# A change to a kernel

A Trainium2 kernel in raw Bass. Each change is traced through the code before it is run; then its result is given, and at the end why.

## The inputs

From the reference program:

~~~python
kernel_name = 'mk_flamingo_gated_d4_seqx_r8_bd17b5'
~~~

The reference program's inputs, by name, type and shape:

~~~text
x: float32 [32, 128, 128]
ctx_1024: float32 [32, 77, 128]
mask_BxSxS2_if1: int32 [32, 128, 77]
g_xattn: float32 [4]
g_ffn: float32 [4]
L0_xattn_W: float32 [128, 256]
L0_xattn_b: float32 [128]
L0_ffn_w_gate: float32 [384, 128]
L0_ffn_w_up: float32 [384, 128]
L0_ffn_w_down: float32 [128, 384]
L1_xattn_in_proj_weight: float32 [384, 128]
L1_xattn_in_proj_bias: float32 [384]
L1_xattn_out_w: float32 [128, 128]
L1_xattn_out_b: float32 [128]
L1_ffn_Wp: float32 [128, 128]
L1_ffn_sim_matrix: float32 [8, 128]
L1_ffn_temperature: float32 []
L1_ffn_W1: float32 [8, 128, 512]
L1_ffn_b1: float32 [8, 512]
L1_ffn_W2: float32 [8, 512, 128]
L1_ffn_b2: float32 [8, 128]
L2_xattn_Wq: float32 [128, 128]
L2_xattn_Wkv: float32 [128, 256]
L2_xattn_Wproj: float32 [128, 128]
L2_xattn_q_gamma: float32 [8]
L2_xattn_k_gamma: float32 [8]
L2_ffn_W1: float32 [128, 512]
L2_ffn_b1: float32 [512]
L2_ffn_quantum_phases: float32 [512]
L2_ffn_quantum_weights_real: float32 [512]
L2_ffn_quantum_weights_imag: float32 [512]
L2_ffn_W2: float32 [512, 128]
L2_ffn_b2: float32 [128]
L3_xattn_Wq: float32 [128, 128]
L3_xattn_Wk: float32 [128, 128]
L3_xattn_Wv: float32 [128, 128]
L3_xattn_Wo: float32 [128, 128]
L3_xattn_bo: float32 [128]
L3_ffn_gate_w: float32 [16, 128]
L3_ffn_Wg: float32 [16, 512, 128]
L3_ffn_Wu: float32 [16, 512, 128]
L3_ffn_Wd: float32 [16, 128, 512]
L3_ffn_Sg: float32 [256, 128]
L3_ffn_Su: float32 [256, 128]
L3_ffn_Sd: float32 [128, 256]
~~~

## The kernel

This version passes the check below. Parts that the changes do not touch are left out, as marked.

~~~python
from contextlib import ExitStack
import concourse.bass as bass
from concourse import mybir
F32 = mybir.dt.float32
BF16 = mybir.dt.bfloat16
I32 = mybir.dt.int32
I16 = mybir.dt.int16
ALU = mybir.AluOpType
ACT = mybir.ActivationFunctionType
X = mybir.AxisListType.X
RMAX = bass.bass_isa.ReduceOp.max
P = 128
D = 128
NT = 32
KEYS = 77
HEADS = 16
HD = D // HEADS
GROUPS = 4
HG = HEADS // GROUPS
NTOK = NT * P
BLK = 512
NBLK = NTOK // BLK
TB = BLK // P
MAGIC = 12582912.0
# ... lines 25 to 34 left out
    def one(self, name):
        self.made.append(self.nc.alloc_semaphore(f"{self.stage}_{name}"))
        return self.made[-1]
# ... lines 38 to 49 left out
def constants(nc, t, d):
    with ExitStack() as ctx:
# ... lines 52 to 64 left out
        def _(pool):
            step = Chain(pool, pool_steps)
            step(pool.memset(t["ident"][:], 0.0))
            step(pool.affine_select(out=t["ident"][:], in_=t["ident"][:], compare_op=ALU.not_equal, fill=1.0,
                                    base=0, pattern=[[-1, P]], channel_multiplier=1))
# ... lines 70 to 72 left out
            step(pool.affine_select(out=t["headmask"][:], in_=t["headmask"][:], compare_op=ALU.is_ge, fill=0.0,
                                    base=0, pattern=[[-HD, HEADS]], channel_multiplier=1))
            step(pool.affine_select(out=t["headmask"][:], in_=t["headmask"][:], compare_op=ALU.is_ge, fill=0.0,
                                    base=HD - 1, pattern=[[HD, HEADS]], channel_multiplier=-1))
            step(pool.tensor_scalar(t["blockones"][:].rearrange("p (h d) -> p h d", d=HD),
                                    t["headmask"][:].unsqueeze(2).broadcast_to([P, HEADS, HD]),
                                    1.0 / HD, None, ALU.mult))
# ... lines 80 to 99 left out
    def __init__(self, nc, ctx, t, stage, s, dst, who, bank=0, ring=True, banks=2, chunks=CHUNKS, like=None, ready=False, rows=None):
        self.t, self.dst, self.who, self.bank, self.ring, self.banks = t, dst, who, bank, ring, banks
        self.at = [slice(sum(chunks[:c]), sum(chunks[:c + 1])) for c in range(len(chunks))]
# ... lines 103 to 107 left out
        self.rows, self.ranked = rows, s.one("ranked")
# ... lines 109 to 119 left out
        return next(c for c, at in enumerate(self.at) if at.stop >= (b + 1) * TB)
# ... lines 121 to 123 left out
        at = self.at[c]
# ... lines 125 to 132 left out
        at = self.at[c]
# ... lines 134 to 137 left out
        at = self.at[c]
# ... lines 139 to 171 left out
def concat_linear(nc, t, d):
    WB = 32
    NW = 9 * P // WB
    with ExitStack() as ctx:
        s = Sems(nc, ctx, "l0x")
        norm = Norm(nc, ctx, t, "l0x", s, two_blocks(t["stage"]), ("pool", "pool", "pool", "act"))
        loads, summed, mean_ready, mixed, mixed_kept, linear, residual = (
            s.one("loads"), s.one("summed"), s.one("mean_ready"), s.one("mixed"), s.one("mixed_kept"), s.one("linear"), s.one("residual"))
        mix_clear, weights, w_steps = s.one("mix_clear"), s.one("weights"), s.one("w_steps")
# ... lines 181 to 183 left out
        ps, w = t["ps"], t["wstat"]
# ... lines 185 to 279 left out
def norm_project(nc, t, d, layer, bias_qk=False, row_any=None):
    CH = 8
# ... lines 282 to 288 left out
        ps, w = t["ps"], t["wstat"]
# ... lines 290 to 369 left out
def attention(nc, t, d, layer, gate_at, bias_v=False, bias_out=False, masked=False):
    AHEAD = 4
    GK = HG * KEYS
    PIECES, L = 3, 103
    FROM = [(0, 0, 0, 77), (0, 77, 0, 26), (1, 0, 26, 51), (1, 51, 0, 52), (2, 0, 52, 25), (2, 25, 0, 77), (2, 102, 0, 1)]
    MV = 4
    with ExitStack() as ctx:
        s = Sems(nc, ctx, layer)
        loads, mask_step, v_here = s.one("loads"), s.one("mask_step"), s.two("v_here")
        kblk_ready, scored, maxed, shifted, exped, summed, recip, normed = (
# ... lines 380 to 386 left out
        ps, w = t["ps"], t["wstat"]
# ... lines 388 to 454 left out
        def _(pe):
            def score(n):
# ... lines 457 to 463 left out
                for g in range(GROUPS):
                    rows = slice(32 * g, 32 * g + 32)
# ... lines 466 to 468 left out
            def turn(n, c):
# ... lines 470 to 474 left out
                weights = prob[n % 4][:].rearrange("p h k -> p (h k)")
# ... lines 476 to 479 left out
            def weigh(n, c):
# ... lines 481 to 485 left out
                rows = min(L, GK - L * c)
# ... lines 487 to 515 left out
        def _(sc):
# ... lines 517 to 524 left out
            def keep_turned(n):
                if n >= 2:
                    sc.wait_ge(heads_made, n - 1)
                for c in range(PIECES):
                    if c == 2 and n >= 1:
                        keep_out(n - 1)
                    k, rows = PIECES * n + c, min(L, GK - L * c)
# ... lines 532 to 600 left out
def quantised_ffn(nc, t, d, gate_at, later):
# ... lines 602 to 604 left out
    W = C * BLK
# ... lines 606 to 608 left out
    with ExitStack() as ctx:
# ... lines 610 to 615 left out
        h_made, h_q, h_q_act, up_q, o_made, found, o_raised, o_ready, down_made, residual, magic_ready, reduced = (
            s.one(n) for n in ("h_made", "h_q", "h_q_act", "up_q", "o_made", "found", "o_raised", "o_ready", "down_made", "residual", "magic_ready", "reduced"))
        after = Norm(nc, ctx, t, "l0f_after", Sems(nc, ctx, "l0f_after"), two_blocks(t["stage"]), ("pool", "pool", "pool", "act"), bank=4, chunks=(TB,) * NBLK, like=norm)
        q_made, q_kept = s.one("q_made"), s.one("q_kept")
        ps, wraw, wT = t["ps"], t["l0f_wraw"], t["l0f_wT"]
        def sb(name, shape, dt=F32):
            return ctx.enter_context(nc.sbuf_tensor("l0f_" + name, shape, dt))
# ... lines 623 to 770 left out
        def _(sc):
# ... lines 772 to 783 left out
            def later_values(b):
                sc.wait_ge(vl_made, b + 1)
                sc.activation(vall[:, b * BLK:(b + 1) * BLK], ps[0:KEYS, 7, :], ACT.Copy).then_inc(vl_kept, 1)
            norm.root(sc, 0)
            norm.root(sc, 1)
            for b in range(3):
                sc.wait_ge(w_turned, b + 1)
                sc.activation(wT[:, b * C * P:(b + 1) * C * P], ps[:, 2 + b, 0:C * P], ACT.Copy).then_inc(w_kept, 1)
# ... lines 792 to 806 left out
            for j in range(NBLK):
                sc.activation(qu(j), at(up, j), ACT.Copy, scale=col(UP, 3)).then_inc(up_q, 1)
            sc.wait_ge(scales, 4)
            for j in range(NBLK - BY_ACT, NBLK):
                sc.activation(qg(j), at(gate, j), ACT.Copy, scale=col(H, 3)).then_inc(h_q_act, 1)
# ... lines 812 to 839 left out
        def _(pe):
# ... lines 841 to 851 left out
            def everywhere(k, n):
                pe.wait_ge(own_max, n)
                if n >= 2:
                    pe.wait_ge(found, n - 1)
# ... lines 856 to 873 left out
            pe.wait_ge(found, 4)
# ... lines 875 to 897 left out
            def query(b):
                pe.wait_ge(after.kept, b + 1)
                if b == 0:
                    pe.wait_ge(found, 5)
# ... lines 902 to 917 left out
def route_scores(nc, t, d, stage, E, norm):
    with ExitStack() as ctx:
        s = Sems(nc, ctx, stage + "r")
        rows = t["own_rows"]
# ... lines 922 to 926 left out
        ps, w = t["ps"], t["wstat"]
# ... lines 928 to 978 left out
        def _(sc):
            def squares(b):
                sc.wait_ge(made, b + 1)
                for i in range(TB):
                    n = b * TB + i
                    sc.activation(place(b, i)[:, 0:P], place(b, i)[:, 0:P], ACT.Square, accum_out=norms[:, n:n + 1]).then_inc(squared, 1)
# ... lines 985 to 1006 left out
        def _(pool):
            for b in range(NBLK):
                ln.centre(pool, "pool", b)
            pool.memset(t["reset"][:], 1.0).then_inc(reset_step, 1)
# ... lines 1011 to 1013 left out
        def _(v):
            step = Chain(v, steps)
            def take(b):
                v.wait_ge(made, b + 1)
                if norm:
                    v.wait_ge(squared, TB * (b + 1))
                src = ps[:, 2 + b % DEPTH * BANKS:2 + b % DEPTH * BANKS + BANKS, 0:PER * M].rearrange("p b (i m) -> p b i m", m=M)[:, :, :, M - E:M]
                dst = raw if norm else t["scores"]
                v.tensor_copy(dst[:, b * TB:(b + 1) * TB, :].rearrange("p (b i) e -> p b i e", b=BANKS), src).then_inc(out, 1)
# ... lines 1023 to 1062 left out
def top_two(nc, t, E, gate_at):
    with ExitStack() as ctx:
        s = Sems(nc, ctx, "top2")
        steps, rank_ready, shifted, exp_ready = s.one("steps"), s.one("rank_ready"), s.one("shifted"), s.one("exp_ready")
        def sb(name, shape):
            return ctx.enter_context(nc.sbuf_tensor("top2_" + name, shape, F32))
        rank, work, best = (sb(n, [P, NT, E]) for n in ("rank", "work", "best"))
        one, two = t["hots"]
        v1, v2, first, p1, p2 = (sb(n, [P, NT]) for n in ("v1", "v2", "first", "p1", "p2"))
        sc_ = t["scores"][:, :, 0:E]
        wide = lambda a: a[:].unsqueeze(2).broadcast_to([P, NT, E])
        block = ctx.enter_context(nc.Block())
        @block.gpsimd
        def _(pool):
            pool.iota(rank[:], pattern=[[0, NT], [-1, E]], base=E, channel_multiplier=0, allow_small_or_imprecise_dtypes=True).then_inc(rank_ready, 1)
        @block.vector
        def _(v):
            step = Chain(v, steps)
            def pick(a, top, hot):
                step(v.tensor_reduce(top[:], a, X, ALU.max))
                step(v.tensor_tensor(work[:], a, wide(top), ALU.is_equal))
                step(v.tensor_tensor(work[:], work[:], rank[:], ALU.mult))
                step(v.tensor_reduce(first[:], work[:], X, ALU.max))
                step(v.tensor_tensor(hot[:], rank[:], wide(first), ALU.is_equal))
# ... lines 1087 to 1090 left out
            v.tensor_tensor(p2[:], v2[:], v1[:], ALU.subtract).then_inc(shifted, 1)
# ... lines 1092 to 1095 left out
            step(v.tensor_tensor(t["sel"][:].rearrange("p e n -> p n e"), one[:], two[:], ALU.add))
            step(v.tensor_copy(t["share"][:, 0:NT], p1[:]))
            v.tensor_tensor(t["share"][:, NT:2 * NT], p2[:], p1[:], ALU.mult)
# ... lines 1099 to 1102 left out
def token_layer(nc, u, d, E, K, gate_at, out):
    STEPS, HIGH = 15, 8
    C = 2
    G = TB
    CH = NT
    NHI = G
    QE = 4
    CX = 4
    NUP = 2 * CX * P
    WIDTH = 3 * CX * P
    W, R, AHEAD = 3, 4, 4
    digit = [float(2 ** (28 - 2 * j)) for j in range(STEPS)]
    UNITS_A_STEP = 3
    assert P // E == HD
    with ExitStack() as ctx:
        s = Sems(nc, ctx, "topk")
# ... lines 1119 to 1127 stand in the diff
        loads, gate_made, up_made, gelu_ready, up_kept, h_ready, down_made, out_kept, added, x_stored, rows_stored = (
            s.one("loads"), s.one("gate_made"), s.one("up_made"), s.one("gelu_ready"), s.one("up_kept"), s.one("h_ready"), s.one("down_made"),
            s.one("out_kept"), s.one("added"), s.one("x_stored"), s.one("rows_stored"))
        wu_came, wd_came = ([s.one(f"{n}{p}") for p in range(W)] for n in ("wu_came", "wd_came"))
        row_came = [s.one(f"row_came{p}") for p in range(R)]
        taken, row_turned, row_kept, x_made, x_acted, x_ready, x_down, y_ready, y_added, pool_step = (
            s.one(n) for n in ("taken", "row_turned", "row_kept", "x_made", "x_acted", "x_ready", "x_down", "y_ready", "y_added", "pool_step"))
        def sb(name, shape, dt=F32):
            return ctx.enter_context(nc.sbuf_tensor("topk_" + name, shape, dt))
        def sbs(name, shape, n, dt=F32):
            return [sb(f"{name}{p}", shape, dt) for p in range(n)]
        score, reset, rows = sb("score", [P, E, NT]), u["reset"], u["own_rows"]
# ... lines 1140 to 1148 stand in the diff
        enough, fewer, sel, hi = sb("enough", [P, E]), sb("fewer", [P, E, NT]), sb("sel", [P, E, NT]), sb("hi", [P, E, NT])
        lo_16 = sb("lo_16", [P, E * NT], BF16)
        iota_lo, iota_hi, tile, token = sb("iota_lo", [P, P]), sb("iota_hi", [P, NHI]), sb("tile", [P, CH], BF16), sb("token", [P, 1])
# ... lines 1152 to 1155 left out
        ga, up_sb, shared = sbs("ga", [P, BLK], 2), sbs("up_sb", [P, BLK], 2), sbs("shared", [P, BLK], 2)
        h = [u["xc"][:, (4 + 2 * p) * BLK:(6 + 2 * p) * BLK].rearrange("p (c k) -> p c k", c=C) for p in range(2)]
        wu, wd = sbs("wu", [P, NUP], W), sbs("wd", [P, WIDTH - NUP], W)
# ... lines 1159 to 1165 stand in the diff
        raw = u["scores"][:, :, 0:E]
        flat = lambda a: a[:].rearrange("p e n -> p (e n)")
# ... lines 1168 to 1174 stand in the diff
        cols = lambda b: slice(b * BLK, (b + 1) * BLK)
        wide = dict(channel_multiplier=0, allow_small_or_imprecise_dtypes=True)
        N_CONSTS = 13
        def list_bank(e):
            return 5 if e < AHEAD and e % 2 else 7
# ... lines 1180 to 1190 stand in the diff
                    sp.wait_ge(x_made, CX * (g - W + 1))
                sp.dma_start(wu[p][:], d["l3f_W"][g, :, 0:NUP]).then_inc(wu_came[p], 16)
# ... lines 1193 to 1196 left out
        def _(pool):
            step = Chain(pool, consts)
            for k in range(3):
                step(pool.memset(cand[:, k:k + 1], (k + 1) * int(digit[0])))
                step(pool.memset(first_low[:, k:k + 1], (k + 1) * int(digit[HIGH])))
            step(pool.iota(ordinal[:], pattern=[[1, 3]], base=1, **wide))
            step(pool.tensor_copy(tri[:], u["tri"][:]))
            step(pool.tensor_copy(ones[:], u["ones"][:]))
            step(pool.iota(iota_lo[:], pattern=[[1, P]], base=0, **wide))
            step(pool.iota(iota_hi[:], pattern=[[1, NHI]], base=1, **wide))
            step(pool.iota(tile[:], pattern=[[1, CH]], base=0, **wide))
            step(pool.iota(token[:], pattern=[[0, 1]], base=1, channel_multiplier=1, allow_small_or_imprecise_dtypes=True))
# ... lines 1209 to 1217 left out
            for b in range(NBLK):
                for c in range(C):
                    multiply(b, c)
# ... lines 1221 to 1234 stand in the diff
                for i in range(TB):
                    pool.indirect_dma_start(out=xg[g % R][:, i, :], out_offset=None, in_=u["rows"], in_offset=spot(g, i)).then_inc(row_came[g % R], 16)
            def add_rows(g):
# ... lines 1238 to 1252 stand in the diff
                if g >= 1:
# ... lines 1254 to 1261 stand in the diff
            pool.wait_ge(y_added, 16 * TB * E)
        @block.scalar
        def _(sc):
            sc.wait_ge(shifted, 1)
            sc.activation(score[:], score[:], ACT.Exp).then_inc(exp_ready, 1)
# ... lines 1267 to 1271 left out
            def keep_up(b, c):
# ... lines 1273 to 1275 left out
                sc.activation(up_sb[c][:], ps[:, 5 + 2 * c, :], ACT.Copy).then_inc(up_kept, 1)
            def keep_out(b):
# ... lines 1278 to 1280 left out
                sc.activation(shared[b % 2][:], ps[:, 2 + b % 2, :], ACT.Copy, scale=gate).then_inc(out_kept, 1)
            for b in range(NBLK):
                for c in range(C):
                    gelu(b, c)
# ... lines 1285 to 1290 stand in the diff
            keep_out(NBLK - 1)
            def number(q):
                at = slice(q * QE * NT, (q + 1) * QE * NT)
                sc.wait_ge(hi_hot_ready, q + 1)
                sc.activation(hi_num[:, at, 0, :], hi_hot[:, at, :], ACT.Copy, scale=token[:]).then_inc(hi_token_ready, 1)
            def keep_rows(g):
                sc.wait_ge(row_turned, g + 1)
                if g >= 2:
                    sc.wait_ge(x_made, CX * (g - 1))
                sc.activation(xgT[g % 2][:], ps[:, 6, :], ACT.Copy).then_inc(row_kept, 1)
            def gelu_x(g, c):
                k = CX * g + c
# ... lines 1303 to 1306 left out
            number(0)
            keep_rows(0)
# ... lines 1309 to 1322 stand in the diff
                if b >= 1:
                    pe.wait_ge(up_kept if i else gelu_ready, C * (b - 1) + c + 1)
# ... lines 1325 to 1337 left out
            def unit(k):
# ... lines 1339 to 1341 left out
                elif 1 <= b <= NBLK and i in (2, 5):
# ... lines 1343 to 1346 left out
            pe.wait_ge(probs_ready, 1)
            segs = score[:].rearrange("p e (s i) -> p (e s) i", i=NT * E // P)
            for i in range(NT * E // P):
                ins = pe.transpose(ps[:, 3, i * P:(i + 1) * P], segs[:, :, i], ident[:])
            ins.then_inc(seg_turned, 1)
# ... lines 1352 to 1358 stand in the diff
            while done < 6 * NBLK + 6:
                unit(done)
                done += 1
            pe.wait_ge(spread_ready, 2)
# ... lines 1363 to 1374 stand in the diff
                pe.wait_ge(lo_ready, e + 1)
                if e >= 2:
                    pe.wait_ge(taken, e if e > AHEAD else e - 1)
                for i in range(CH):
                    ins = pe.matmul(ps[:, list_bank(e), 0:2 * NHI], lo_hot[e % 2][:, :, i], hi_num[:, e * CH + i, :, :].rearrange("p k h -> p (k h)"),
                                    start=(i == 0), stop=(i == CH - 1))
                ins.then_inc(listed, 1)
            def turn_rows(g):
# ... lines 1383 to 1385 left out
                for i in range(TB):
                    ins = pe.transpose(ps[:, 6, i * P:(i + 1) * P], xg[g % R][:, i, 0:D], ident[:])
# ... lines 1388 to 1393 stand in the diff
                if k >= 2:
                    pe.wait_ge(x_ready, k - 1)
                for i in range(2):
                    ins = pe.matmul(ps[:, 2 * (c % 2) + i, :], wu[g % W][:, (i * CX + c) * P:(i * CX + c + 1) * P], xgT[g % 2][:], start=True, stop=True)
                ins.then_inc(x_made, 1)
            def down_x(g):
                pe.wait_ge(x_ready, CX * (g + 1))
                pe.wait_ge(wd_came[g % W], 16 * (g // W + 1))
                if g == 1:
                    pe.wait_ge(taken, AHEAD)
                if g >= 2:
                    pe.wait_ge(y_ready, g - 1)
                for i in range(TB):
                    for c in range(CX):
# ... lines 1408 to 1425 stand in the diff
        @block.vector
        def _(v):
# ... lines 1428 to 1435 stand in the diff
            v.tensor_tensor(by_tile(score), by_tile(score), over_e(total), ALU.mult).then_inc(probs_ready, 1)
            v.wait_ge(consts, 7)
            v.wait_ge(seg_turned, 1)
            step(v.tensor_copy(seg_score, ps[:, 3, :]))
            for j in range(STEPS):
                part = high if j < HIGH else low
                for k in range(3):
# ... lines 1443 to 1489 stand in the diff
                v.tensor_tensor(lo_hot[e % 2][:], lo_table[:], lo_16[:, e * CH:(e + 1) * CH].unsqueeze(1).broadcast_to([P, P, CH]),
                                ALU.is_equal).then_inc(lo_ready, 1)
            def high_hot(q):
                at = slice(q * QE * NT, (q + 1) * QE * NT)
                v.tensor_tensor(hi_hot[:, at, :], iota_hi[:].unsqueeze(1).broadcast_to([P, QE * NT, NHI]),
                                flat(hi)[:, at].unsqueeze(2).broadcast_to([P, QE * NT, NHI]), ALU.is_equal).then_inc(hi_hot_ready, 1)
                v.wait_ge(hi_hot_ready, q + 1)
                v.tensor_tensor(hi_num[:, at, 1, :].rearrange("p (c n) h -> p c n h", n=CH), hi_hot[:, at, :].rearrange("p (c n) h -> p c n h", n=CH),
                                tile[:].unsqueeze(1).unsqueeze(3).broadcast_to([P, QE, CH, NHI]), ALU.mult).then_inc(hi_tile_ready, 1)
            def take(e):
                v.wait_ge(listed, e + 1)
                nums = ps[:, list_bank(e), 0:2 * NHI]
                step(v.tensor_scalar(slot[e % 2][:], nums[:, 0:NHI], float(NT), -float(NT), ALU.mult, ALU.add))
                step(v.tensor_tensor(slot[e % 2][:], slot[e % 2][:], nums[:, NHI:2 * NHI], ALU.add))
                v.tensor_scalar(u["slots"][:, e * G:(e + 1) * G], slot[e % 2][:], 0.0, None, ALU.max).then_inc(taken, 1)
            def multiply_x(g, c):
                v.wait_ge(x_acted, CX * g + c + 1)
                if g >= 2 and c == 0:
                    v.wait_ge(x_down, g - 1)
                v.tensor_tensor(xh[g % 2][:, c, :], gx[c % 2][:], ps[:, 2 * (c % 2) + 1, :], ALU.mult).then_inc(x_ready, 1)
            def weigh(g):
                v.wait_ge(x_down, g + 1)
                if g >= 2:
# ... lines 1513 to 1542 stand in the diff
    G = u["G"]
    GS = G * P
    RW = D if two_choices else D + E
    NHI = NG * G if two_choices else G
    CH = NT
    NC = 2 if two_choices else E
    with ExitStack() as ctx:
# ... lines 1550 to 1553 left out
        table_ready = s.one("table_ready")
        rows_ready, stored = s.one("rows_ready"), s.one("stored")
        def sb(name, shape, dt=F32):
            return ctx.enter_context(nc.sbuf_tensor(f"{stage}_slots_{name}", shape, dt))
        rows, zero = u["own_rows"], sb("zero", [P, RW])
        rank = sb("rank", [P, E, NT])
        lo, hi, tile = sb("lo", [P, NC * CH]), sb("hi", [P, NC * CH]), sb("tile", [P, CH])
# ... lines 1561 to 1563 left out
        lo_table, lo_16 = sb("lo_table", [P, P, CH], BF16), sb("lo_16", [P, NC * CH], BF16)
# ... lines 1565 to 1574 left out
        ps = u["ps"]
        sel = u["sel"]
        flat = lambda a: a[:].rearrange("p e n -> p (e n)")
        W = E * NT
# ... lines 1579 to 1581 left out
        def _(pool):
            step = Chain(pool, iotas)
            step(pool.memset(zero[:], 0.0))
            step(pool.iota(iota_lo[:], pattern=[[1, P]], base=0, **wide))
            step(pool.iota(iota_hi[:], pattern=[[1, NHI]], base=0, **wide))
            step(pool.iota(iota_e[:], pattern=[[1, E]], base=0, **wide))
            step(pool.iota(iota_g[:], pattern=[[1, NG]], base=0, **wide))
            step(pool.iota(tile[:], pattern=[[1, CH]], base=0, **wide))
# ... lines 1590 to 1592 left out
        def _(sp):
            by_tile = lambda a: a.rearrange("(n p) f -> p n f", p=P)
            sp.wait_ge(iotas, 1)
            if not two_choices:
                sp.dma_start(by_tile(u["sum_rows"]), zero[:, 0:D].unsqueeze(1).broadcast_to([P, NT + TB, D])).then_inc(stored, 16)
                sp.wait_ge(rows_ready, 1)
            sp.dma_start(by_tile(u["rows"][NTOK:NTOK + BLK, :]), zero[:].unsqueeze(1).broadcast_to([P, TB, RW])).then_inc(stored, 16)
            sp.dma_start(by_tile(u["rows"][0:NTOK, :]), rows[:]).then_inc(stored, 16)
            sp.wait_ge(stored, 32 if two_choices else 48)
        @block.scalar
        def _(sc):
            sc.wait_ge(iotas, 2)
            sc.activation(lo_table[:], iota_lo[:].unsqueeze(2).broadcast_to([P, P, CH]), ACT.Copy).then_inc(table_ready, 1)
            def take(j, p):
                sc.wait_ge(listed[p], j + 1)
                sc.activation(nums[:].rearrange("p h k -> p k h"), ps[:, 4, 0:2 * NHI].rearrange("p (k h) -> p k h", k=2), ACT.Copy).then_inc(taken[p], 1)
            sc.wait_ge(iotas, 6)
            sc.activation(hi_table[:], iota_hi[:].unsqueeze(1).broadcast_to([P, CH, NHI]), ACT.Copy).then_inc(table_ready, 1)
            sc.activation(tile_table[:], tile[:].unsqueeze(2).broadcast_to([P, CH, NHI]), ACT.Copy).then_inc(table_ready, 1)
            for p in range(2):
                sc.wait_ge(hi_found, 1)
                sc.activation(hi_wide[p][:], hi[:, p * CH:(p + 1) * CH].unsqueeze(2).broadcast_to([P, CH, NHI]), ACT.Copy).then_inc(hi_spread, 1)
            take(0, 1)
        @block.tensor
        def _(pe):
            pe.matmul(ps[:, 1, 0:W], u["tri"][:], flat(sel), start=True, stop=True).then_inc(sums, 1)
            pe.matmul(ps[:, 2, 0:W], u["ones"][:], flat(sel), start=True, stop=True).then_inc(sums, 1)
# ... lines 1620 to 1629 left out
        def _(v):
            step = Chain(v, steps)
            v.wait_ge(sums, 2)
            step(v.tensor_tensor_scan(flat(rank), flat(u["reset"]), ps[:, 2, 0:W], 0.0, ALU.mult, ALU.add))
# ... lines 1634 to 1649 left out
            v.tensor_scalar(hi[:], hi[:], MAGIC, MAGIC, ALU.add, ALU.subtract).then_inc(hi_found, 1)
            v.wait_ge(hi_found, 1)
            step(v.scalar_tensor_tensor(lo_16[:], hi[:], -float(P), lo[:], ALU.mult, ALU.add))
            v.wait_ge(table_ready, 3)
            def low(p):
                v.tensor_tensor(lo_hot[p][:], lo_table[:], lo_16[:, p * CH:(p + 1) * CH].unsqueeze(1).broadcast_to([P, P, CH]),
                                ALU.is_equal).then_inc(lo_ready[p], 1)
            def high(p):
# ... lines 1658 to 1678 left out
def chosen_experts(nc, u, d, stage, E, NG, C):
    G = u["G"]
    GS = G * P
    W = 3
# ... lines 1683 to 1686 left out
    with ExitStack() as ctx:
# ... lines 1688 to 1692 left out
        ps = u["ps"]
# ... lines 1694 to 1697 left out
        zero, for_load, warm = (sbs(n, [P, 1], 1)[0] for n in ("zero", "for_load", "warm"))
# ... lines 1699 to 1702 left out
        def _(pool):
            pool.memset(zero[:], 0.0).then_inc(load_step, 1)
            for g in range(NG):
# ... lines 1706 to 1709 left out
                pool.tensor_tensor(for_load[:], zero[:], zero[:], ALU.add).then_inc(load_step, 1)
# ... lines 1711 to 1777 left out
        def _(sc):
            def keep(g):
# ... lines 1780 to 1782 left out
                sc.activation(xgT[g % 2][:], ps[:, 6 + g % 2, 0:GS], ACT.Copy).then_inc(x_kept, 1)
# ... lines 1784 to 1798 left out
        def _(v):
# ... lines 1800 to 1809 left out
            for g in range(NG):
# ... lines 1811 to 1816 left out
                v.tensor_tensor(y[g % W][:], ps[:, 4 + g % 2, 0:GS].rearrange("p (i d) -> p i d", d=D),
                                b2.unsqueeze(1).broadcast_to([P, G, D]), ALU.add).then_inc(y_ready, 1)
def combine_project(nc, t, d, layer, later):
    KB = 352
    NK = NT * KEYS // KB
    R = 8
    with ExitStack() as ctx:
# ... lines 1824 to 1836 left out
        ps, w = t["ps"], t["wstat"]
# ... lines 1838 to 1842 left out
        zero, for_load = (sbs(n, [P, 1], 1)[0] for n in ("zero", "for_load"))
# ... lines 1844 to 1847 left out
        at = lambda b: slice(b * TB, (b + 1) * TB)
# ... lines 1849 to 1855 left out
        def _(pool):
            pool.memset(zero[:], 0.0).then_inc(load_step, 1)
            for n in range(NT):
# ... lines 1859 to 1861 left out
                pool.tensor_tensor(for_load[:], zero[:], zero[:], ALU.add).then_inc(load_step, 1)
# ... lines 1863 to 2056 left out
def sine_ffn(nc, t, d, stage, gate_at, w_later):
    C = 4
    K = NBLK * C
# ... lines 2060 to 2065 left out
        after = Norm(nc, ctx, t, stage + "_after", Sems(nc, ctx, stage + "_after"), lambda n: t["xc"][:, n * P:(n + 1) * P], ("pool", "pool", "act", "dve"),
                     ring=False, chunks=(5 * TB, TB, TB, TB), rows=t["row_any"])
# ... lines 2068 to 2073 left out
        ps = t["ps"]
# ... lines 2075 to 2284 left out
def build(nc, d, out, stages=range(8)):
    with ExitStack() as ctx:
        t = {}
        def sb(name, shape, dt=F32):
            t[name] = ctx.enter_context(nc.sbuf_tensor(f"sb_{name}", shape, dt))
# ... lines 2290 to 2299 left out
        sb("ones", [P, P])
        sb("eps_ln", [P, 1])
        sb("tri", [P, P])
        sb("plus_half", [P, 32])
        sb("headmask", [P, HEADS])
        sb("blockones", [P, P])
# ... lines 2306 to 2309 left out
        sb("share", [P, 2 * NT])
# ... lines 2311 to 2321 left out
        t["ps"] = ctx.enter_context(nc.psum_tensor("ps", [P, 8, 512], F32))
# ... lines 2323 to 2331 left out
        def token_choice():
            with ExitStack() as own:
                u = dict(t)
                E = 16
                def sb(name, shape, dt=F32):
                    return own.enter_context(nc.sbuf_tensor(f"l3f_route_{name}", shape, dt))
                u["own_rows"], u["scores"], u["reset"] = sb("own_rows", [P, NT, D + E]), sb("scores", [P, NT, E]), sb("reset", [P, E, NT])
                u["slots"] = sb("slots", [P, E * TB], I32)
                u["rows"] = nc.dram_tensor("l3f_rows", (NTOK, D + E), F32).ap()
                route_scores(nc, u, d, "l3f", E, False)
                token_layer(nc, u, d, E, BLK, 7, out)
        def routed(stage, E, NG, G, select, norm, experts, two_choices=False):
            with ExitStack() as own:
                u = dict(t)
                u["G"] = G
                def sb(name, shape, dt=F32):
                    return own.enter_context(nc.sbuf_tensor(f"{stage}_route_{name}", shape, dt))
                RW = D if two_choices else D + E
# ... lines 2350 to 2352 left out
                u["rows"] = nc.dram_tensor(stage + "_rows", (NTOK + BLK, RW), F32).ap()
# ... lines 2354 to 2396 left out
def laid_out(i):
# ... lines 2398 to 2414 left out
    def rows(w):
        E, F, _ = w.shape
        return w.reshape(E, F // P, P, D).transpose(0, 2, 1, 3).reshape(E, P, F // P * D)
    def column(b):
        E, F = b.shape
# ... lines 2420 to 2443 left out
~~~

## The check

Each version is built for the chip and then run in the instruction-level simulator with its race detector on. The run must end, and the outputs must be finite and agree with the reference within bounds. A version can fail by a data race, a semaphore race, a deadlock, NaN or inf, wrong values, a read of memory that it has not written, or a refusal by the build. The simulator fills memory that was never written with NaN and refuses most reads of bytes that still belong to an earlier tile.

## Change 1, to the kernel above

~~~diff
--- before.py
+++ after.py
@@ -1119,9 +1119,8 @@
         steps, shifted, exp_ready, probs_ready, seg_turned, counted, summed, spread_ready, spread = (
             s.one("steps"), s.one("shifted"), s.one("exp_ready"), s.one("probs_ready"), s.one("seg_turned"), s.one("counted"),
             s.one("summed"), s.one("spread_ready"), s.one("spread"))
-        above_ready, equal_ready, prefixed, rank_e_ready, enough_ready, few, tied, chosen, weighed = (
-            s.one("above_ready"), s.one("equal_ready"), s.one("prefixed"), s.one("rank_e_ready"), s.one("enough_ready"), s.one("few"),
-            s.one("tied"), s.one("chosen"), s.one("weighed"))
+        above_ready, equal_ready, prefixed, prefix_read, weighed = (
+            s.one("above_ready"), s.one("equal_ready"), s.one("prefixed"), s.one("prefix_read"), s.one("weighed"))
         consts, table_ready, hi_hot_ready, hi_token_ready, hi_tile_ready, lo_ready, listed = (
             s.one("consts"), s.one("table_ready"), s.one("hi_hot_ready"), s.one("hi_token_ready"), s.one("hi_tile_ready"), s.one("lo_ready"),
             s.one("listed"))
@@ -1140,9 +1139,10 @@
         top, total = sb("top", [P, NT]), sb("total", [P, NT])
         seg_score, seg_count = u["xc"][:, 3 * E * NT:4 * E * NT], sbs("seg_count", [P, 3], 2)
         junk = [u["xc"][:, k * E * NT:(k + 1) * E * NT] for k in range(3)]
-        high, low, found, reached, nextf, ordinal = sb("high", [P, 1]), sb("low", [P, 1]), sb("found", [P, 1]), sb("reached", [P, 3]), sb("nextf", [P, 3]), sb("ordinal", [P, 3])
+        found, reached, ordinal = sb("found", [P, 1]), sb("reached", [P, 3]), sb("ordinal", [P, 3])
+        high, low, nextf, limits = u["ps"][:, 1, 64:65], u["ps"][:, 1, 65:66], u["ps"][:, 1, 68:71], u["ps"][:, 1, 72:72 + E].bitcast(I32)
         cand, cand_low, base, first_low = sb("cand", [P, 3], I32), sb("cand_low", [P, 3], I32), sb("base", [P, 1], I32), sb("first_low", [P, 3], I32)
-        parts, parts_int, limits = sb("parts", [P, 2, E]), sb("parts_int", [P, 2, E], I32), sb("limits", [P, E], I32)
+        parts, parts_int = sb("parts", [P, 2, E]), sb("parts_int", [P, 2, E], I32)
         above, equal = sb("above", [P, E, NT], BF16), sb("equal", [P, E, NT], BF16)
         tri, ones = sb("tri", [P, P], BF16), sb("ones", [P, P], BF16)
         scan_a, scan_e, rank_a, rank_e, rank = (sb(n, [P, E, NT]) for n in ("scan_a", "scan_e", "rank_a", "rank_e", "rank"))
@@ -1159,7 +1159,7 @@
         xg, xgT, gx = sbs("xg", [P, TB, D + E], R), up_sb, ga
         y = [a[:].rearrange("p (i d) -> p i d", d=D) for a in shared]
         xh = [u["xnT"][:, p * CX * BLK:(p + 1) * CX * BLK].rearrange("p (c k) -> p c k", c=CX) for p in range(2)]
-        zero, idle = sb("zero", [P, 1]), sb("idle", [P, 1])
+        idle = sb("idle", [P, 1])
         out_rows = out.rearrange("p (n f) -> (p n) f", f=D)
         ps, ident = u["ps"], u["ident"]
         gate = u["gate"][:, gate_at:gate_at + 1]
@@ -1168,7 +1168,11 @@
         by_tile = lambda a: a[:].rearrange("p e n -> p n e")
         over_e = lambda a: a[:].unsqueeze(2).broadcast_to([P, NT, E])
         over_n = lambda a: a.unsqueeze(2).broadcast_to([P, E, NT])
-        in_bank = lambda b: ps[:, b, :].rearrange("p (e n) -> p e n", n=NT)
+        PARTS = [(0, QE), (QE, E)]
+        Q0 = QE * NT
+        tri_above, ones_above = [ps[:, 0, 0:Q0], ps[:, 1, Q0:]], [ps[:, 0, Q0:2 * Q0], ps[:, 2, Q0:]]
+        ones_equal, tri_equal = [ps[:, 6, 0:Q0], ps[:, 3, Q0:]], [ps[:, 6, Q0:2 * Q0], ps[:, 4, Q0:]]
+        by_expert = lambda a: a.rearrange("p (e n) -> p e n", n=NT)
         weights = rows[:, :, D:D + E].rearrange("p n e -> p e n")
         mask_e = u["to_heads"][:, P - HEADS:P]
         block = ctx.enter_context(nc.Block())
@@ -1180,11 +1184,11 @@
         @block.sync
         def _(sp):
             sp.dma_start(w[:], d["l3s_W"][0, :, :]).then_inc(loads, 16)
+            sp.wait_ge(weighed, 1)
+            sp.dma_start(u["rows"].rearrange("(p n) f -> p n f", p=P), rows[:]).then_inc(rows_stored, 16)
             for b in range(NBLK):
                 sp.wait_ge(added, b + 1)
                 sp.dma_start(out[:, cols(b)], u["x"][:, cols(b)]).then_inc(x_stored, 16)
-            sp.wait_ge(weighed, 1)
-            sp.dma_start(u["rows"].rearrange("(p n) f -> p n f", p=P), rows[:]).then_inc(rows_stored, 16)
             for g in range(E):
                 p = g % W
                 if g >= W:
@@ -1221,14 +1225,6 @@
                 if b >= 1:
                     add(b - 1)
             add(NBLK - 1)
-            pool.wait_ge(few, 1)
-            pool.wait_ge(equal_ready, 1)
-            pool.wait_ge(above_ready, 1)
-            pool.tensor_tensor(fewer[:], fewer[:], equal[:], ALU.mult).then_inc(tied, 1)
-            pool.wait_ge(tied, 1)
-            pool.tensor_tensor(sel[:], fewer[:], above[:], ALU.add).then_inc(chosen, 1)
-            pool.wait_ge(chosen, 1)
-            pool.tensor_tensor(weights, sel[:], score[:], ALU.mult).then_inc(weighed, 1)
             def spot(g, i):
                 return bass.IndirectOffsetOnAxis(ap=u["slots"][:, g * TB + i:g * TB + i + 1], axis=0)
             def load_rows(g):
@@ -1238,15 +1234,14 @@
                 for i in range(TB):
                     pool.indirect_dma_start(out=out_rows, out_offset=spot(g, i), in_=y[g % 2][:, i, :], in_offset=None, compute_op=ALU.add).then_inc(y_added, 16)
             def pause():
-                pool.tensor_tensor(idle[:], zero[:], zero[:], ALU.add).then_inc(pool_step, 1)
-            pool.memset(zero[:], 0.0).then_inc(pool_step, 1)
+                pool.memset(idle[:], 0.0).then_inc(pool_step, 1)
             pool.wait_ge(rows_stored, 16)
-            pool.wait_ge(x_stored, 16 * NBLK)
             for g in range(R):
                 pool.wait_ge(taken, g + 1)
+                pause()
                 pool.wait_ge(pool_step, g + 1)
-                pause()
                 load_rows(g)
+            pool.wait_ge(x_stored, 16 * NBLK)
             for g in range(E):
                 pool.wait_ge(y_ready, g + 1)
                 pool.wait_ge(row_turned, g + 1)
@@ -1254,8 +1249,8 @@
                     pool.wait_ge(y_added, 16 * TB * g)
                 if g + R < E:
                     pool.wait_ge(taken, g + R + 1)
+                pause()
                 pool.wait_ge(pool_step, R + g + 1)
-                pause()
                 add_rows(g)
                 if g + R < E:
                     load_rows(g + R)
@@ -1285,6 +1280,9 @@
                     keep_up(b, c)
                 if b >= 1:
                     keep_out(b - 1)
+                if b == 0:
+                    sc.wait_ge(probs_ready, 1)
+                    sc.activation(weights, score[:], ACT.Copy).then_inc(weighed, 1)
                 if b == 1:
                     sc.wait_ge(consts, N_CONSTS)
                     sc.activation(lo_table[:], iota_lo[:].unsqueeze(2).broadcast_to([P, P, CH]), ACT.Copy).then_inc(table_ready, 1)
@@ -1309,14 +1307,12 @@
             for g in range(E):
                 gelu_x(g, 0)
                 gelu_x(g, 1)
-                if g == 0:
-                    number(1)
                 if g + 1 < E:
                     keep_rows(g + 1)
                 gelu_x(g, 2)
+                if 1 <= g < E // QE:
+                    number(g)
                 gelu_x(g, 3)
-                if 1 <= g < E // QE - 1:
-                    number(g + 1)
         @block.tensor
         def _(pe):
             def product(b, c, i):
@@ -1352,7 +1348,7 @@
             done = 6
             for j in range(STEPS):
                 pe.wait_ge(counted, 3 * j + 3)
-                pe.matmul(ps[:, j % 2, 0:3], u["blockones"][:], seg_count[j % 2][:], start=True, stop=True).then_inc(summed, 1)
+                pe.matmul(ps[:, 0, 0:3], u["blockones"][:], seg_count[j % 2][:], start=True, stop=True).then_inc(summed, 1)
                 while done < 6 * NBLK + 6 and done < 6 + UNITS_A_STEP * (j + 1):
                     unit(done)
                     done += 1
@@ -1363,12 +1359,14 @@
             pe.matmul(ps[:, 1, 0:2 * E], u["ones"][:], parts[:].rearrange("p i e -> p (i e)"), start=True, stop=True).then_inc(spread, 1)
             pe.wait_ge(out_kept, NBLK)
             pe.wait_ge(consts, N_CONSTS)
-            pe.wait_ge(above_ready, 1)
-            pe.matmul(ps[:, 0, :], tri[:], flat(above), start=True, stop=True)
-            pe.matmul(ps[:, 2, :], ones[:], flat(above), start=True, stop=True).then_inc(prefixed, 1)
-            pe.wait_ge(equal_ready, 1)
-            pe.matmul(ps[:, 3, :], ones[:], flat(equal), start=True, stop=True).then_inc(prefixed, 1)
-            pe.matmul(ps[:, 4, :], tri[:], flat(equal), start=True, stop=True).then_inc(prefixed, 1)
+            def prefixes(k):
+                at = slice(PARTS[k][0] * NT, PARTS[k][1] * NT)
+                pe.wait_ge(above_ready, k + 1)
+                pe.matmul(ones_above[k], ones[:], flat(above)[:, at], start=True, stop=True).then_inc(prefixed, 1)
+                pe.wait_ge(equal_ready, k + 1)
+                pe.matmul(ones_equal[k], ones[:], flat(equal)[:, at], start=True, stop=True)
+                pe.matmul(tri_equal[k], tri[:], flat(equal)[:, at], start=True, stop=True)
+                pe.matmul(tri_above[k], tri[:], flat(above)[:, at], start=True, stop=True).then_inc(prefixed, 1)
             def list_tokens(e):
                 pe.wait_ge(hi_token_ready, e // QE + 1)
                 pe.wait_ge(hi_tile_ready, e // QE + 1)
@@ -1388,6 +1386,8 @@
                 ins.then_inc(row_turned, 1)
             def up_x(g, c):
                 k = CX * g + c
+                if k == 0:
+                    pe.wait_ge(prefix_read, 2)
                 if c == 0:
                     pe.wait_ge(row_kept, g + 1)
                     pe.wait_ge(wu_came[g % W], 16 * (g // W + 1))
@@ -1408,18 +1408,24 @@
                         ins = pe.matmul(ps[:, 4 + g % 2, i * P:(i + 1) * P], xh[g % 2][:, c, i * P:(i + 1) * P], wd[g % W][:, c * P:(c + 1) * P],
                                         start=(c == 0), stop=(c == CX - 1))
                 ins.then_inc(x_down, 1)
-            for e in range(AHEAD):
-                list_tokens(e)
+            prefixes(0)
+            list_tokens(0)
+            list_tokens(1)
+            prefixes(1)
             turn_rows(0)
             for g in range(E):
                 up_x(g, 0)
+                if g == 1:
+                    list_tokens(3)
                 up_x(g, 1)
                 if g + 1 < E:
                     turn_rows(g + 1)
                 up_x(g, 2)
+                if g == 0:
+                    list_tokens(2)
                 up_x(g, 3)
-                if g + AHEAD < E:
-                    list_tokens(g + AHEAD)
+                if g >= 1 and g + 3 < E:
+                    list_tokens(g + 3)
                 if g >= 1:
                     down_x(g - 1)
             down_x(E - 1)
@@ -1428,8 +1434,7 @@
             step = Chain(v, steps)
             step(v.tensor_reduce(top[:], raw, X, ALU.max))
             v.tensor_tensor(by_tile(score), raw, over_e(top), ALU.subtract).then_inc(shifted, 1)
-            step(v.memset(high[:], 0.0))
-            step(v.memset(low[:], 0.0))
+            step(v.memset(ps[:, 1, 64:66], 0.0))
             v.wait_ge(exp_ready, 1)
             step(v.tensor_reduce(total[:], by_tile(score), X, ALU.add))
             step(v.reciprocal(total[:], total[:]))
@@ -1443,47 +1448,54 @@
                     v.tensor_scalar(junk[k], seg_score, cand[:, k:k + 1].bitcast(F32), None, ALU.is_ge, ALU.add,
                                     accum_out=seg_count[j % 2][:, k:k + 1]).then_inc(counted, 1)
                 if j >= 1 and j != HIGH:
-                    step(v.scalar_tensor_tensor(part[:], found[:], digit[j - 1], part[:], ALU.mult, ALU.add))
+                    step(v.scalar_tensor_tensor(part, found[:], digit[j - 1], part, ALU.mult, ALU.add))
                 if j != HIGH - 1 and j + 1 < STEPS:
-                    step(v.scalar_tensor_tensor(nextf[:], ordinal[:], digit[j + 1], part[:].broadcast_to([P, 3]), ALU.mult, ALU.add))
+                    step(v.scalar_tensor_tensor(nextf, ordinal[:], digit[j + 1], part.broadcast_to([P, 3]), ALU.mult, ALU.add))
                 v.wait_ge(summed, j + 1)
-                step(v.tensor_scalar(reached[:], ps[:, j % 2, 0:3], float(K) * E / P, None, ALU.is_ge, ALU.add, accum_out=found[:]))
+                step(v.tensor_scalar(reached[:], ps[:, 0, 0:3], float(K) * E / P, None, ALU.is_ge, ALU.add, accum_out=found[:]))
                 if j < HIGH - 1:
-                    step(v.scalar_tensor_tensor(cand[:], found[:].broadcast_to([P, 3]), digit[j], nextf[:], ALU.mult, ALU.add))
+                    step(v.scalar_tensor_tensor(cand[:], found[:].broadcast_to([P, 3]), digit[j], nextf, ALU.mult, ALU.add))
                 elif j == HIGH - 1:
-                    step(v.scalar_tensor_tensor(high[:], found[:], digit[j], high[:], ALU.mult, ALU.add))
-                    step(v.tensor_copy(base[:], high[:]))
+                    step(v.scalar_tensor_tensor(high, found[:], digit[j], high, ALU.mult, ALU.add))
+                    step(v.tensor_copy(base[:], high))
                     step(v.tensor_tensor(cand[:], first_low[:], base[:].broadcast_to([P, 3]), ALU.bitwise_or))
                 elif j + 1 < STEPS:
-                    step(v.scalar_tensor_tensor(cand_low[:], found[:].broadcast_to([P, 3]), digit[j], nextf[:], ALU.mult, ALU.add))
+                    step(v.scalar_tensor_tensor(cand_low[:], found[:].broadcast_to([P, 3]), digit[j], nextf, ALU.mult, ALU.add))
                     step(v.tensor_tensor(cand[:], cand_low[:], base[:].broadcast_to([P, 3]), ALU.bitwise_or))
-            v.tensor_scalar(parts[:, 0, :], mask_e, high[:], None, ALU.mult).then_inc(spread_ready, 1)
-            step(v.scalar_tensor_tensor(low[:], found[:], digit[STEPS - 1], low[:], ALU.mult, ALU.add))
-            v.tensor_scalar(parts[:, 1, :], mask_e, low[:], None, ALU.mult).then_inc(spread_ready, 1)
+            v.tensor_tensor(parts[:, 0, :], mask_e, high.broadcast_to([P, E]), ALU.mult).then_inc(spread_ready, 1)
+            step(v.scalar_tensor_tensor(low, found[:], digit[STEPS - 1], low, ALU.mult, ALU.add))
+            v.tensor_tensor(parts[:, 1, :], mask_e, low.broadcast_to([P, E]), ALU.mult).then_inc(spread_ready, 1)
             v.wait_ge(spread, 1)
             step(v.tensor_copy(parts_int[:].rearrange("p i e -> p (i e)"), ps[:, 1, 0:2 * E]))
-            step(v.tensor_tensor(limits[:], parts_int[:, 0, :], parts_int[:, 1, :], ALU.bitwise_or))
-            limit = over_n(limits[:].bitcast(F32))
-            v.tensor_tensor(above[:], score[:], limit, ALU.is_gt).then_inc(above_ready, 1)
-            v.tensor_tensor(equal[:], score[:], limit, ALU.is_equal).then_inc(equal_ready, 1)
-            v.wait_ge(prefixed, 1)
-            step(v.tensor_tensor_scan(flat(scan_a), flat(reset), ps[:, 2, :], 0.0, ALU.mult, ALU.add))
-            v.tensor_scalar(enough[:], scan_a[:, :, NT - 1], -1.0, float(K), ALU.mult, ALU.add).then_inc(enough_ready, 1)
-            v.wait_ge(prefixed, 3)
-            step(v.tensor_tensor_scan(flat(scan_e), flat(reset), ps[:, 3, :], 0.0, ALU.mult, ALU.add))
-            step(v.tensor_copy(rank_e[:, :, 0:1], in_bank(4)[:, :, 0:1]))
-            v.tensor_tensor(rank_e[:, :, 1:NT], in_bank(4)[:, :, 1:NT], scan_e[:, :, 0:NT - 1], ALU.add).then_inc(rank_e_ready, 1)
-            v.wait_ge(rank_e_ready, 1)
-            v.wait_ge(enough_ready, 1)
-            v.tensor_tensor(fewer[:], rank_e[:], over_n(enough[:]), ALU.is_lt).then_inc(few, 1)
-            step(v.tensor_copy(rank_a[:, :, 0:1], in_bank(0)[:, :, 0:1]))
-            step(v.tensor_tensor(rank_a[:, :, 1:NT], in_bank(0)[:, :, 1:NT], scan_a[:, :, 0:NT - 1], ALU.add))
-            step(v.tensor_tensor(rank[:], rank_e[:], over_n(enough[:]), ALU.min))
-            step(v.tensor_tensor(rank[:], rank[:], rank_a[:], ALU.add))
-            step(v.tensor_scalar(hi[:], rank[:], 1.0 / P, -0.5 + 0.5 / P, ALU.mult, ALU.add))
-            step(v.tensor_scalar(hi[:], hi[:], MAGIC, MAGIC, ALU.add, ALU.subtract))
-            step(v.scalar_tensor_tensor(lo_16[:], flat(hi), -float(P), flat(rank), ALU.mult, ALU.add))
-            v.wait_ge(table_ready, 1)
+            step(v.tensor_tensor(limits, parts_int[:, 0, :], parts_int[:, 1, :], ALU.bitwise_or))
+            def compare(k):
+                es = slice(*PARTS[k])
+                limit = limits[:, es].bitcast(F32).unsqueeze(2).broadcast_to([P, es.stop - es.start, NT])
+                v.tensor_tensor(above[:, es, :], score[:, es, :], limit, ALU.is_gt).then_inc(above_ready, 1)
+                v.tensor_tensor(equal[:, es, :], score[:, es, :], limit, ALU.is_equal).then_inc(equal_ready, 1)
+            def ranks(k):
+                es, at = slice(*PARTS[k]), slice(PARTS[k][0] * NT, PARTS[k][1] * NT)
+                share = enough[:, es].unsqueeze(2).broadcast_to([P, es.stop - es.start, NT])
+                in_a, in_e = by_expert(tri_above[k]), by_expert(tri_equal[k])
+                v.wait_ge(prefixed, 2 * k + 1)
+                step(v.tensor_tensor_scan(flat(scan_a)[:, at], flat(reset)[:, at], ones_above[k], 0.0, ALU.mult, ALU.add))
+                step(v.tensor_scalar(enough[:, es], scan_a[:, es, NT - 1], -1.0, float(K), ALU.mult, ALU.add))
+                v.wait_ge(prefixed, 2 * k + 2)
+                step(v.tensor_tensor_scan(flat(scan_e)[:, at], flat(reset)[:, at], ones_equal[k], 0.0, ALU.mult, ALU.add))
+                step(v.tensor_copy(rank_e[:, es, 0:1], in_e[:, :, 0:1]))
+                step(v.tensor_tensor(rank_e[:, es, 1:NT], in_e[:, :, 1:NT], scan_e[:, es, 0:NT - 1], ALU.add))
+                step(v.tensor_copy(rank_a[:, es, 0:1], in_a[:, :, 0:1]))
+                v.tensor_tensor(rank_a[:, es, 1:NT], in_a[:, :, 1:NT], scan_a[:, es, 0:NT - 1], ALU.add).then_inc(prefix_read, 1)
+                step(v.tensor_tensor(fewer[:, es, :], rank_e[:, es, :], share, ALU.is_lt))
+                step(v.tensor_tensor(fewer[:, es, :], fewer[:, es, :], equal[:, es, :], ALU.mult))
+                step(v.tensor_tensor(sel[:, es, :], fewer[:, es, :], above[:, es, :], ALU.add))
+                step(v.tensor_tensor(rank[:, es, :], rank_e[:, es, :], share, ALU.min))
+                v.wait_ge(prefix_read, k + 1)
+                step(v.tensor_tensor(rank[:, es, :], rank[:, es, :], rank_a[:, es, :], ALU.add))
+                step(v.tensor_scalar(hi[:, es, :], rank[:, es, :], 1.0 / P, -0.5 + 0.5 / P, ALU.mult, ALU.add))
+                step(v.tensor_scalar(hi[:, es, :], hi[:, es, :], MAGIC, MAGIC, ALU.add, ALU.subtract))
+                step(v.scalar_tensor_tensor(lo_16[:, at], flat(hi)[:, at], -float(P), flat(rank)[:, at], ALU.mult, ALU.add))
+                step(v.scalar_tensor_tensor(hi[:, es, :], hi[:, es, :], 1.0, sel[:, es, :], ALU.add, ALU.mult))
             def low_hot(e):
                 if e >= 2:
                     v.wait_ge(listed, e - 1)
@@ -1513,30 +1525,38 @@
                     v.wait_ge(y_added, 16 * TB * (g - 1))
                 v.scalar_tensor_tensor(y[g % 2], ps[:, 4 + g % 2, :].rearrange("p (i d) -> p i d", d=D), gate,
                                        xg[g % R][:, :, D + g:D + g + 1].broadcast_to([P, TB, D]), ALU.mult, ALU.mult).then_inc(y_ready, 1)
+            compare(0)
+            ranks(0)
+            high_hot(0)
+            v.wait_ge(table_ready, 1)
             low_hot(0)
-            v.wait_ge(chosen, 1)
-            step(v.scalar_tensor_tensor(hi[:], hi[:], 1.0, sel[:], ALU.add, ALU.mult))
-            high_hot(0)
             low_hot(1)
+            compare(1)
             take(0)
-            low_hot(2)
             take(1)
-            low_hot(3)
-            take(2)
-            take(3)
-            high_hot(1)
-            low_hot(4)
-            high_hot(2)
-            high_hot(3)
+            ranks(1)
             for g in range(E):
                 if g >= 2:
                     weigh(g - 2)
-                for c in range(CX):
-                    multiply_x(g, c)
-                if g + AHEAD < E:
-                    take(g + AHEAD)
-                if g + AHEAD + 1 < E:
-                    low_hot(g + AHEAD + 1)
+                multiply_x(g, 0)
+                if g == 1:
+                    take(3)
+                multiply_x(g, 1)
+                if g == 0:
+                    low_hot(2)
+                if g == 1:
+                    low_hot(4)
+                multiply_x(g, 2)
+                multiply_x(g, 3)
+                if g == 0:
+                    take(2)
+                    low_hot(3)
+                elif g + 3 < E:
+                    take(g + 3)
+                if 1 <= g and g + 4 < E:
+                    low_hot(g + 4)
+                if g + 1 < E // QE:
+                    high_hot(g + 1)
             weigh(E - 2)
             weigh(E - 1)
 def slot_lists(nc, u, stage, E, NG, two_choices):
~~~

### Trace

1. The diff, hunk by hunk.
 - Semaphores: `rank_e_ready`, `enough_ready`, `few`, `tied`, `chosen` go; `prefix_read` comes.
 - `high`, `low`, `nextf`, `limits` move to PSUM bank 1, columns 64, 65, 68:71, 72:88.
 - `zero` goes. `PARTS` and bank views come: part 0 uses bank 0 (tri 0:128, ones 128:256) and bank 6; part 1 uses banks 1, 2, 3, 4, columns 128:512.
 - SP stores `rows` first. Pool loses the selection; `pause` becomes a memset; the `x_stored` wait moves down.
 - ACT writes `weights`; the `number` calls move.
 - PE: `summed` always uses bank 0; `prefixes(k)`; `up_x` waits for `prefix_read`; the list order changes.
 - DVE: PSUM operands, `compare(k)`, `ranks(k)`, a new order in the expert loop.

2. Are the PSUM operands legal? The Trainium skill's PSUM page allows VectorE one tensor input from PSUM; a second reads as zeros. `scalar_tensor_tensor(part, found[:], digit[j - 1], part, ...)` has `found` in SBUF and `part` in PSUM: one. `nextf` takes `ordinal` (SBUF) and `part`; `cand` takes `found` and `nextf`; `parts` takes `mask_e` and `high`; `compare` takes `score` and `limit`. Each has one. Outputs are F32 or I32, both 4 bytes. Closed.

3. Who writes the moved scalars first? `v.memset(ps[:, 1, 64:66], 0.0)` covers high and low. `nextf` is written at j=0 before `cand` reads it; at j=7 it is skipped and not read; at j=8 it is rewritten. `limits` is written before `compare`. The spread matmul writes bank 1, columns 0:32, with `start=True`; that clears bits, not data, and it follows `spread_ready` 2, after which DVE waits for `spread`. Closed.

4. `summed` in bank 0 for every j: can matmul j+1 overwrite before `reached` of j is read? PE waits `counted` 3j+6, and those counts follow the `step(...reached...)` in DVE order, with `cand` depending on it. At j=0 and 7 the order is the same. The printed unit evacuations use banks 2, 3, 5 and 7; part of the unit code is left out. The bank 1 scalars therefore meet no printed PE write in the loop.

5. Unmasked weights: `sc.wait_ge(probs_ready, 1)` precedes the copy of `score`. DVE reaches `probs_ready` after `exp_ready`, which ACT raised earlier, so no cycle. Only listed tokens are gathered, so the mask is not needed in the stored column. SP waits `weighed` 1 before storing, and Pool waits `rows_stored` 16. Closed.

6. Pool pauses: the first loop reaches `pool_step` 1..4 with waits 1..4; the second reaches 5..20 with waits R+g+1 = 5..20. `idle` is written only. `x_stored` is still awaited before the first `add_rows`. Closed.

7. `prefixes(0)` against `compare(0)` and `ranks(0)`. PE: wait `above_ready` 1; ones_above[0] into bank 0, columns 128:256, `prefixed` becomes 1; wait `equal_ready` 1; ones_equal[0] and tri_equal[0] into bank 6; then `pe.matmul(tri_above[k], ...)` into bank 0, columns 0:128, `prefixed` becomes 2. DVE: above, equal (raising `equal_ready`), then `v.wait_ge(prefixed, 2 * k + 1)`, which is 1, then the scan reading `ones_above[0]`, bank 0, columns 128:256. What keeps the tri_above[0] write away from that scan? PE waits on nothing after `equal_ready` 1, which DVE raised before the scan. DVE waits for `prefixed` 2 only after the scan. So nothing orders a PE write of bank 0 and a VectorE read of bank 0, on all four quadrants.

8. Do the two really overlap? Both sides are released by the end of the equal comparison. PE has two 128-column matmuls first, roughly 0.1 to 0.2 µs by the issue gaps; the scan covers 128 elements at 0.96 GHz plus its fixed cost. The windows meet or nearly meet. The PSUM page says such a pair raises `PSUM_COLLISION` even at disjoint columns, and asks for semaphore guards by bank × quadrant. The bytes differ, so a byte-only test would see nothing; a bank-level test finds the pair.

9. `prefixes(1)`: the scan reads bank 2 at `prefixed` 3 while PE writes banks 3, 4, then 1. The equal half of `compare(1)` reads `limits` in bank 1, but tri_above[1] follows `equal_ready` 2. No clash. The split is clean for part 1 and not for part 0.

10. Reuse of bank 6 by `turn_rows(0)`: it follows `prefixes(1)`, whose `above_ready` 2 comes after all of `ranks(0)`. `up_x(0, 0)` writes banks 0 and 1 after `prefix_read` 2, whose increment is on the last PSUM read of `ranks(1)`; that covers banks 2, 3 and 4 too.

11. Lists. list 0 uses bank 7, list 1 bank 5, list 2 bank 7 after `taken` 1, list 3 bank 5 after `taken` 2, list 4 bank 7 after `taken` 3, and list 5 after `taken` 5. `down_x(1)` takes bank 5 after `taken` 4. At g=0 DVE makes `low_hot(2)` after `multiply_x(0, 1)`; PE lists 2 before `up_x(0, 3)`; DVE takes it after `multiply_x(0, 3)`. At g=1 list 3 follows `up_x(1, 0)`, and `take(3)` follows `multiply_x(1, 0)`. list 4 needs `hi_token_ready` 2: `high_hot(1)` ends g=0 and `number(1)` follows `gelu_x(1, 2)`. A middle trip, g=5: list 8 needs high part 2, made at g=1 and numbered at g=2. Last: list 15 at g=12, `take(15)` at g=12, while Pool asks for `taken` 16 at g=11 after `y_ready` 12, which DVE gives at g=13. No cycle.

12. Rows: Pool's load of expert 3 waits `taken` 4, met at DVE g=1; PE's `turn_rows(2)` at g=1 needs only `taken` 3. `lo_hot[e % 2]` is guarded by `listed` e-1. Closed.

13. Values: each scan starts at an expert boundary, 0 or 128. `hi` is masked per part before `high_hot(0)`, which reads experts 0 to 3 only. The formula matches the old one.

14. Weighing: control flow, values and space look sound. One fault remains, unordered on every schedule: in part 0 the DVE scan of bank 0 against PE's `tri_above[0]` write to bank 0. The forecast is a PSUM bank conflict; the doubt is whether the detector works at bank level.

Verdict before the run: it fails with a data race (chance of passing: 27 in 100).

### Result

The version failed with a data race.

~~~text
PsumBankConflict: PSUM bank conflict (core 0): DVE READ(ps) and the earlier PE WRITE(ps) both use PSUM bank 0, partitions 0-31, and nothing orders them: the earlier instruction is PE instruction #4625 and engine DVE is only synchronized with PE instructions through #4622.
Prior Instruction I-17382 :  PE Matmult out=[dt.float32@ps_set:[[4096, 128], [1, 128]]] in=[dt.bfloat16@topk_above_set:[[512, 128], [1, 128]], dt.bfloat16@topk_tri_set:[[128, 128], [1, 128]]] start_tensor_calc=True stop_tensor_calc=True tile_size=(128, 128) tile_position=(0, 0)  update:S[topk_prefixed]++1
Current Instruction I-18799 : DVE TensorScalarPtr wait:S[topk_prefixed]>=1 out=[dt.float32@topk_scan_a_set:[[512, 128], [1, 128]]] in=[dt.float32@l3f_route_reset_set:[[512, 128], [1, 128]], 0, dt.float32@ps_set+128:[[4096, 128], [1, 128]]] op0=AluOpType.mult reverse0=False op1=AluOpType.add reverse1=False apply_transpose=False is_tensor_scalar_addr=False is_scalar_tensor_tensor=True is_tensor_tensor_scan=True negate_second_output=False  update:S[topk_steps]++1
~~~

## Trying a fix

Steps 7 and 8 found this. PE instruction #4625, update `topk_prefixed`, is the `tri_above[0]` matmul at `ps_set` column 0; the DVE scan waits only for `topk_prefixed` >= 1, reads `ps_set+128`, also bank 0, and is synchronised through #4622. Moving `ones_above[0]` to bank 2, columns 0:128, separates them and keeps the early scan.

~~~diff
--- before.py
+++ after.py
@@ -1171,5 +1171,5 @@
         PARTS = [(0, QE), (QE, E)]
         Q0 = QE * NT
-        tri_above, ones_above = [ps[:, 0, 0:Q0], ps[:, 1, Q0:]], [ps[:, 0, Q0:2 * Q0], ps[:, 2, Q0:]]
+        tri_above, ones_above = [ps[:, 0, 0:Q0], ps[:, 1, Q0:]], [ps[:, 2, 0:Q0], ps[:, 2, Q0:]]
         ones_equal, tri_equal = [ps[:, 6, 0:Q0], ps[:, 3, Q0:]], [ps[:, 6, Q0:2 * Q0], ps[:, 4, Q0:]]
         by_expert = lambda a: a.rearrange("p (e n) -> p e n", n=NT)
~~~

The scan now reads bank 2 while PE writes banks 6 and 0. Bank 2 is free by then: PE has waited for `out_kept` NBLK. The next write there, `ones_above[1]`, follows `above_ready` 2, which DVE raises after all of `ranks(0)`, and it uses columns 128:512. No allocation or count changes. The remaining risk is a second fault in the new expert loop or in left-out code. Chance of passing: 84 in 100.

The patched version passed the check.

The run confirms that the bank 0 conflict is gone and that no second fault shows in the check; the patched version was not run on a chip. The patch cures the fault: the scan has its own bank, and no wait is added. It gives up only the packing of part 0 into banks 0 and 6. Waiting for `prefixed` 2 before the first scan of `ranks(0)` would also mend it, but would lose that early start.

## Why change 1 failed

The deciding rule is in the message and in the Trainium skill's page on PSUM: two engines may not use one bank and quadrant at once, even at disjoint columns. Before the change the `ones` and `tri` products of `above` lay in banks 2 and 0, and the `tri` matmul was issued before the matmul that raised `prefixed` to 1. On a chip an overlap raises `PSUM_COLLISION` and can spoil the scan's data; nothing prevents one, though an actual overlap was not run.

The trace in hindsight. Steps 7 and 8 decided it, and both hold: step 7 found the unordered pair, step 8 applied the bank rule to disjoint columns. The result settles step 14's doubt: the detector works per bank. Step 4 rested partly on unit code that is left out, and step 8's overlap in time was an estimate. Steps 9 to 12 found no second fault, and the patched version, which keeps the lines they traced, passed the check.

To carry over. When matmul results are packed into fewer PSUM banks and the consumer is released between them, check that each bank released at a semaphore value gets no later PE write, in the 32-partition quadrants being read, that is unordered with the read, whatever the columns.
